# A change to a kernel

A Trainium2 kernel in Tile. Each change is traced through the code before it is run; then its result is given, and at the end why.

## The kernel

This version passes the check below.

~~~python
import math
from contextlib import ExitStack
import concourse.bass as bass
import concourse.tile as tile
from concourse import mybir
from concourse.bass import ts
from concourse.masks import make_identity
from concourse._compat import with_exitstack
F32 = mybir.dt.float32
BF16 = mybir.dt.bfloat16
I32 = mybir.dt.int32
U8 = mybir.dt.uint8
AF = mybir.ActivationFunctionType
ALU = mybir.AluOpType
AX = mybir.AxisListType
PSUM = bass.MemoryType.PSUM
P = 128
FMAX = 3.4028234663852886e38
MAGIC = 12582912.0
LN_EPS = 1e-5
LAG = 30.0
RMS_EPS = 1e-8
QUANT_EPS = 1e-5
@with_exitstack
def layer(
    ctx: ExitStack,
    tc: tile.TileContext,
    x: bass.AP,
    latent_ctx: bass.AP,
    mask: bass.AP,
    ln_x_g: bass.AP,
    ln_x_b: bass.AP,
    ln_l_g: bass.AP,
    ln_l_b: bass.AP,
    q_gamma: bass.AP,
    k_gamma: bass.AP,
    w_q: bass.AP,
    w_kv: bass.AP,
    w_out: bass.AP,
    b_out: bass.AP,
    w1: bass.AP,
    conv_w: bass.AP,
    conv_b: bass.AP,
    w2: bass.AP,
    out: bass.AP,
    behind: bass.AP | None,
):
    nc = tc.nc
    _, NL, D = x.shape
    NX = latent_ctx.shape[1]
    DH = q_gamma.shape[0]
    H = D // DH
    NPAIR = H * DH // P
    ND = D // P
    HID = w1.shape[0]
    NH = HID // P
    NQB = NL // P
    G = 256
    QPG = G // P
    NG = NL // G
    QW = 512
    NU = NL // QW
    NSUB = QW // P
    assert QW == 512 and NSUB * D == NPAIR * QW
    assert D == 256 and NPAIR == 2 and NL % 512 == 0
    x_t = x.rearrange("o (n p) d -> p (o n) d", p=P)
    out_t = out.rearrange("o (n p) d -> p (o n) d", p=P)
    NCB = (NX + P - 1) // P
    NLB = NL // P
    NKB = NCB + NLB
    NK = NKB * P
    const = ctx.enter_context(tc.tile_pool(name="const", bufs=1))
    sm = ctx.enter_context(tc.tile_pool(name="sm", bufs=4))
    ident = const.tile([P, P], F32, name="ident")
    make_identity(nc, ident)
    ident16 = const.tile([P, P], BF16, name="ident16")
    nc.vector.tensor_copy(ident16, ident)
    ones = const.tile([P, P], F32, name="ones")
    nc.gpsimd.memset(ones, 1.0)
    ones16 = const.tile([P, P], BF16, name="ones16")
    nc.vector.memset(ones16, 1.0)
    neg_half = const.tile([P, 2 * H], F32, name="neg_half")
    nc.gpsimd.memset(neg_half, -0.5)
    def inverse_root(x, floor, op, rows, shape, gpsimd=nc.gpsimd):
        gpsimd.tensor_scalar(x, x, floor, None, op)
        e = neg_half[:rows, : shape[-1]] if len(shape) == 1 else neg_half[
            :rows, : shape[0] * shape[1]
        ].rearrange("p (a b) -> p a b", a=shape[0])
        gpsimd.tensor_tensor(x, x, e, ALU.pow)
    wo_sb = const.tile([P, ND, D], F32, name="wo_sb")
    bo_sb = const.tile([P, D], F32, name="bo_sb")
    w1T = const.tile([P, ND, HID], BF16, name="w1T")
    w2T = const.tile([P, NH, D], BF16, name="w2T")
    cw_sb = const.tile([P, NH, 3], F32, name="cw_sb")
    cb_sb = const.tile([P, NH], F32, name="cb_sb")
    w_mean = const.tile([P, 2], F32, name="w_mean")
    maskc = const.tile([P, NCB], F32, name="maskc")
    OFF = 1
    xq_all = const.tile([P, ND, NL + 2 * OFF], BF16, name="xq_all")
    units1 = const.tile([P, NQB], F32, name="units1")
    for edge in (OFF - 1, OFF + NL):
        nc.gpsimd.memset(xq_all[:, :, edge : edge + 1], 0.0)
    q_un = [const.tile([P, NPAIR * QW], F32, name=f"q_un{g}") for g in range(NU)]
    qT = [t.rearrange("p (j q) -> p j q", j=NPAIR) for t in q_un]
    x1 = [q_un[qb // NSUB].rearrange("p (s d) -> p s d", d=D)[:, qb % NSUB, :] for qb in range(NQB)]
    NC = QW // 32
    sel = const.tile([P, NC], F32, name="sel")
    nc.vector.tensor_copy(sel, ident[:, 0:NC])
    for base in (32, 80, 112):
        nc.vector.tensor_tensor(sel, sel, ident[:, base : base + NC], ALU.add)
    second = const.tile([P, 1], F32, name="second")
    nc.vector.memset(second, 0.0)
    for base in (32, 96):
        nc.vector.memset(second[base : base + 32, :], -1.0)
    att = ExitStack()
    keys = att.enter_context(tc.tile_pool(name="keys", bufs=1))
    kT = keys.tile([P, NPAIR, NK], F32, name="kT")
    v_sb = keys.tile([P, NKB, D], F32, name="v_sb")
    if NX % P:
        nc.gpsimd.memset(kT[:, :, NX : NCB * P], 0.0)
        nc.gpsimd.memset(v_sb[:, NCB - 1, :], 0.0)
    mxp = att.enter_context(tc.tile_pool(name="mxp", bufs=1 if behind is None else 2))
    ps_1 = ctx.enter_context(tc.tile_pool(name="ps_1", bufs=1, space=PSUM))
    loop_ps = ExitStack()
    ps_b = loop_ps.enter_context(tc.tile_pool(name="ps_b", bufs=3, space=PSUM))
    ps_o = loop_ps.enter_context(tc.tile_pool(name="ps_o", bufs=1, space=PSUM))
    def big(name):
        return ps_b.tile([P, 2, 512], F32, tag="big", name=name)
    def bank(name, shape, dtype=F32):
        return ps_1.tile(shape, dtype, tag="bank", name=name)
    def halves(hh):
        return slice(hh * DH, (hh + 1) * DH)
    class InOrder:
        def __init__(self, engine):
            self.engine = engine
        def __getattr__(self, name):
            def call(*args, **kwargs):
                return tc.keep_in_program_order(getattr(self.engine, name)(*args, **kwargs))
            return call
    tensor, vector = InOrder(nc.tensor), InOrder(nc.vector)
    scalar, gpsimd = InOrder(nc.scalar), InOrder(nc.gpsimd)
    units = [(g, pr) for g in range(NU) for pr in range(NPAIR)]
    looked = [NCB] if behind is not None else [*range(NCB, NKB), *range(NCB)]
    NLK = len(looked)
    mxs = {}
    if behind is not None:
        near = const.tile([P, len(units)], F32, name="near")
    def raw_scores(u, j, st, start=True):
        g, pr = units[u]
        for hh in range(2):
            tensor.matmul(
                st[:, hh, :], kT[halves(hh), pr, ts(j, P)], qT[g][halves(hh), pr, :],
                start=start, stop=True,
            )
    def look(u, n):
        j = looked[n]
        st = big("sa")
        raw_scores(u, j, st)
        if behind is not None:
            mxs[u] = mxp.tile([P, 1], F32, tag="mxs", name="mxs")
            vector.tensor_reduce(
                mxs[u], st.rearrange("p h q -> p (h q)"), AX.X, ALU.max
            )
            return
        if n == 0:
            mxs[u] = mxp.tile([P, 2, NC, NLK], F32, tag="mxs", name="mxs")
        if j < NCB:
            sg = mxp.tile([P, 2, QW], F32, tag="sg", name="sg")
            scalar.activation(
                sg, st, AF.Identity, bias=maskc[:, j : j + 1]
            )
            st = sg
        vector.tensor_reduce(
            mxs[u][:, :, :, n], st.rearrange("p h (c i) -> p h c i", i=32), AX.X, ALU.max,
            apply_transpose=True,
        )
    shifts = {}
    beats = [*range(NCB, NCB + 4), *range(NCB), *range(NCB + 4, NKB)]
    beats = [beats[i : i + 3] for i in range(0, NKB, 3)]
    first_beat = beats[0]
    def column_maxima(u):
        if behind is not None:
            m = sm.tile([P, P], F32, tag="m4", name="m4", bufs=2)
            vector.tensor_copy(m, mxs.pop(u).to_broadcast([P, P]))
            return m
        m1 = sm.tile([P, 2 * NC], F32, tag="m1", name="m1", bufs=2)
        vector.tensor_reduce(
            m1, mxs.pop(u).rearrange("p h c j -> p (h c) j"), AX.X, ALU.max
        )
        m4 = sm.tile([P, 4, 2 * NC], F32, tag="m4", name="m4", bufs=2)
        vector.tensor_copy(m4, m1.unsqueeze(1).to_broadcast([P, 4, 2 * NC]))
        return m4
    def transpose_maxima(m4):
        tp = bank("tpm", [P, 2, P])
        tensor.transpose(
            tp[:, 0, :], m4 if behind is not None else m4.rearrange("p a b -> p (a b)"), ident
        )
        return tp
    def row_maxima(tp):
        if behind is not None:
            nm = sm.tile([P, 1], F32, tag="nm", name="nm", bufs=2)
            vector.tensor_reduce(nm, tp[:, 0, :], AX.X, ALU.max, negate=True)
            return tp, nm, None
        nm = sm.tile([P, 32], F32, tag="nm", name="nm", bufs=2)
        hi = sm.tile([P, 32], BF16, tag="hi", name="hi", bufs=2)
        for dst in (hi, nm):
            vector.tensor_reduce(
                dst, tp[:, 0, :].rearrange("p (a i) -> p i a", a=4), AX.X, ALU.max,
                negate=True,
            )
        return tp, nm, hi
    def place_maxima(u, tp, nm, hi):
        if behind is not None:
            bias = sm.tile([P, NCB + 1], F32, tag="bias", name="bias", bufs=2)
            vector.tensor_scalar(bias[:, :NCB], maskc, nm, None, ALU.add)
            vector.tensor_copy(bias[:, NCB:], nm)
            shifts[u] = bias
            return
        val = tp[:, 1, :32]
        vector.scalar_tensor_tensor(val, hi, second, nm, ALU.mult, ALU.add)
        rows = sm.tile([P, NC, 32], BF16, tag="rows", name="rows", bufs=2)
        vector.tensor_tensor(
            rows, val.unsqueeze(1).to_broadcast([P, NC, 32]),
            sel.unsqueeze(2).to_broadcast([P, NC, 32]), ALU.mult,
        )
        shifts[u] = rows.rearrange("p c i -> p (c i)")
    with tc.tile_pool(name="pro", bufs=1, side="right") as pro, tc.tile_pool(
        name="pw", bufs=2, side="right"
    ) as pw:
        groups = [(True, a, 4, P) for a in range(0, NL, 512)]
        for a in range(0, NX, 512):
            n = min(512, NX - a)
            groups.append((False, a, n // P, P) if n >= P else (False, a, 1, n))
        order = [0] + list(range(NL // 512, len(groups))) + list(range(1, NL // 512))
        groups = [groups[i] for i in order]
        toks = {}
        def load(i):
            latent, t0, nb, rows = groups[i]
            t = pw.tile([P, 4, D], F32, tag="tok", name="tok", bufs=8)
            if latent:
                nc.sync.dma_start(t, x_t[:, t0 // P : t0 // P + 4, :])
            else:
                nc.sync.dma_start(
                    t[:rows, :nb, :],
                    latent_ctx[0, t0 : t0 + nb * rows, :].rearrange("(b p) d -> p b d", p=rows),
                )
            toks[i] = t
        load(0)
        load(1)
        def column(name, src, engine):
            t = pro.tile([P, ND], F32, name=name)
            engine.dma_start(t, src.rearrange("(c p) -> p c", p=P))
            return t
        def head_column(name, src):
            t = pro.tile([P, 1], F32, name=name)
            for i in range(P // DH):
                nc.sync.dma_start(t[i * DH : (i + 1) * DH, :], src.rearrange("(d o) -> d o", o=1))
            return t
        lg, lb = column("lg", ln_l_g, nc.scalar), column("lb", ln_l_b, nc.scalar)
        wq_sb = pro.tile([P, ND, D], F32, name="wq_sb")
        nc.scalar.dma_start(wq_sb, w_q.rearrange("(c p) o -> p c o", p=P))
        wkv_sb = pro.tile([P, ND, 2 * D], F32, name="wkv_sb")
        nc.scalar.dma_start(wkv_sb, w_kv.rearrange("(c p) o -> p c o", p=P))
        qg, kg = head_column("qg", q_gamma), head_column("kg", k_gamma)
        xg, xb = column("xg", ln_x_g, nc.sync), column("xb", ln_x_b, nc.sync)
        mask8c = pro.tile([P, NCB], U8, name="mask8c")
        nc.gpsimd.memset(mask8c, 0)
        def load_rest():
            for n in range(2, len(groups)):
                load(n)
            full = NX // P
            nc.sync.dma_start(
                mask8c[:, :full], mask[0, : full * P].rearrange("(j p) -> p j", p=P)
            )
            if NX % P:
                nc.sync.dma_start(
                    mask8c[: NX % P, full : full + 1],
                    mask[0, full * P :].rearrange("(p o) -> p o", o=1),
                )
            fetch_weights()
            nc.sync.dma_start(wo_sb, w_out.rearrange("(c p) o -> p c o", p=P))
            nc.sync.dma_start(bo_sb, b_out.rearrange("(o d) -> o d", o=1).to_broadcast([P, D]))
            nc.sync.dma_start(cw_sb, conv_w.rearrange("(c p) o k -> p c (o k)", p=P))
            nc.sync.dma_start(cb_sb, conv_b.rearrange("(c p) -> p c", p=P))
        moments = {}
        def measure(i):
            latent, _, nb, rows = groups[i]
            t = toks[i]
            st = pw.tile([P, 4, 6], F32, tag="st", name="st")
            mv = pw.tile([P, 4, 2], F32, tag="mv", name="mv", bufs=3)
            rs = pw.tile([P, 4], F32, tag="rs", name="rs", bufs=3)
            for b in range(nb):
                vector.bn_stats(st[:rows, b, :], t[:rows, b, :])
            for b in range(nb):
                vector.bn_aggr(mv[:rows, b, :], st[:rows, b, :])
            r, v = rs[:rows, :nb], mv[:rows, :nb, 1]
            if latent:
                vector.tensor_scalar(r, v, 1.0 + LN_EPS, None, ALU.mult)
                inverse_root(r, LN_EPS * LN_EPS, ALU.add, rows, (nb,), gpsimd)
            else:
                vector.tensor_copy(r, v)
                inverse_root(r, LN_EPS, ALU.add, rows, (nb,), gpsimd)
            moments[i] = mv, rs
        def normalize(i):
            _, _, nb, rows = groups[i]
            t = toks[i]
            mv, rs = moments.pop(i)
            for b in range(nb):
                vector.tensor_scalar(
                    t[:rows, b, :], t[:rows, b, :], mv[:rows, b, 0:1], rs[:rows, b : b + 1],
                    ALU.subtract, ALU.mult,
                )
        feats = {}
        def to_features(i):
            latent, _, nb, rows = groups[i]
            g, b_ = (lg, lb) if latent else (xg, xb)
            n = nb * rows
            t = toks.pop(i)
            feats[i] = pw.tile([P, ND, 512], F32, tag="feat", name="feat")
            tp = big("tp")
            for c in range(ND):
                for b in range(nb):
                    tensor.transpose(
                        tp[:, c, b * rows : (b + 1) * rows], t[:rows, b, ts(c, P)],
                        ident[:rows, :rows],
                    )
            for c in range(ND):
                scalar.activation(
                    feats[i][:, c, :n], tp[:, c, :n], AF.Identity,
                    bias=b_[:, c : c + 1], scale=g[:, c : c + 1],
                )
        to_scale, to_place = [], []
        def head_norm(src, nb, rows, gamma, dst):
            raw = pw.tile([P, 2, D], F32, tag="raw", name="raw", bufs=4)
            sq = pw.tile([P, 2, D], F32, tag="sq", name="sq")
            ss = pw.tile([P, 2, H], F32, tag="ss", name="ss", bufs=4)
            scalar.activation(sq[:rows, :nb, :], src, AF.Square, scale=DH ** -0.5)
            scalar.copy(raw[:rows, :nb, :], src)
            vector.tensor_reduce(
                ss[:rows, :nb, :], sq[:rows, :nb, :].rearrange("p b (h d) -> p b h d", d=DH),
                AX.X, ALU.add,
            )
            s = ss[:rows, :nb, :]
            inverse_root(s, RMS_EPS * RMS_EPS, ALU.max, rows, (nb, H), gpsimd)
            def scale():
                raw_h = raw[:rows, :nb, :].rearrange("p b (h d) -> p b h d", d=DH)
                vector.tensor_tensor(
                    raw_h, raw_h, s.unsqueeze(3).to_broadcast([rows, nb, H, DH]), ALU.mult
                )
            def place():
                tp = ps_o.tile([P, NPAIR, 2 * P], F32, tag="ot", name="tph")
                for b in range(nb):
                    for j in range(NPAIR):
                        tensor.transpose(
                            tp[:, j, b * rows : (b + 1) * rows], raw[:rows, b, ts(j, P)],
                            ident[:rows, :rows],
                        )
                scalar.activation(dst, tp[:, :, : nb * rows], AF.Copy, scale=gamma)
            to_scale.append(scale)
            to_place.append(place)
        def project_kv(j, nb, rows, feat, c0):
            kv = big("kv")
            for b in range(nb):
                for c in range(ND):
                    tensor.matmul(
                        kv[:rows, b, :], feat[:, c, c0 + b * rows : c0 + (b + 1) * rows],
                        wkv_sb[:, c, :], start=(c == 0), stop=(c == ND - 1),
                    )
            head_norm(
                kv[:rows, :nb, :D], nb, rows, kg, kT[:, :, j * P : j * P + nb * rows]
            )
            scalar.copy(v_sb[:rows, j : j + nb, :], kv[:rows, :nb, D:])
        def project_q(qb, feat, c0):
            qp = big("qp")[:, :, :D]
            for b in range(2):
                for c in range(ND):
                    tensor.matmul(
                        qp[:, b, :], feat[:, c, c0 + b * P : c0 + (b + 1) * P], wq_sb[:, c, :],
                        start=(c == 0), stop=(c == ND - 1),
                    )
            g, s = divmod(qb, NSUB)
            head_norm(qp, 2, P, qg, qT[g][:, :, s * P : (s + 2) * P])
        def parts(i):
            latent, t0, nb, rows = groups[i]
            feat = feats.pop(i)
            for b in range(0, nb, 2):
                if latent:
                    yield lambda b=b: project_q(t0 // P + b, feat, b * P)
                n = min(2, nb - b)
                j = t0 // P + b + (NCB if latent else 0)
                yield lambda j=j, n=n, b=b: project_kv(j, n, rows, feat, b * P)
        w_parts = [[], []]
        def fetch_weights():
            for i, w in enumerate((w1, w2)):
                src = w.rearrange("(k a p) d -> p k a d", p=P, k=2)
                for k in range(2):
                    t = pro.tile([P, 4 * D], F32, name=f"w_sb{i}{k}")
                    nc.sync.dma_start(t.rearrange("p (a d) -> p a d", d=w.shape[1]), src[:, k])
                    w_parts[i].append(t)
        def weight_steps(i):
            part = pro.tile([P, 2], F32, name=f"part{i}")
            wr = pro.tile([P, 1], F32, name=f"wr{i}")
            wi = pro.tile([P, NH * D], BF16, name=f"wi{i}")
            wm = w_mean[:, i : i + 1]
            for k, f in enumerate(w_parts[i]):
                vector.tensor_reduce(
                    part[:, k : k + 1], f, AX.X, ALU.add, apply_absolute_value=True
                )
            yield
            tot = bank("tot", [P, 1])
            for k in range(2):
                tensor.matmul(tot, ones, part[:, k : k + 1], start=(k == 0), stop=(k == 1))
            vector.tensor_scalar(wm, tot, 1.0 / (D * HID), QUANT_EPS, ALU.mult, ALU.max)
            vector.reciprocal(wr, wm)
            yield
            for k, f in enumerate(w_parts[i]):
                vector.tensor_scalar(f, f, wr, MAGIC, ALU.mult, ALU.add)
                vector.tensor_scalar(f, f, MAGIC + 1.0, MAGIC - 1.0, ALU.min, ALU.max)
                vector.tensor_scalar(wi[:, ts(k, 4 * D)], f, -MAGIC, None, ALU.add)
                yield
            w3 = wi.rearrange("p (a d) -> p a d", d=(w1, w2)[i].shape[1])
            for k in range(ND):
                tp = big("tpw")[:, 0, :].bitcast(BF16).rearrange("p (n r) -> p n r", n=NH)
                for n in range(NH):
                    tensor.transpose(
                        tp[:, n, :], w3[:, n, ts(k, P)] if i == 0 else w3[:, k, ts(n, P)], ident16
                    )
                if i == 0:
                    vector.tensor_copy(w1T[:, k, :], tp.rearrange("p n r -> p (n r)"))
                else:
                    vector.tensor_copy(w2T[:, :, ts(k, P)], tp)
                yield
        weight_work = [step for i in range(2) for step in [weight_steps(i)] * 6]
        maxima_work = []
        if NLK == 1:
            box = {}
            maxima_work += [
                lambda: look(0, 0), lambda: box.update(m=column_maxima(0)),
                lambda: box.update(m=transpose_maxima(box["m"])),
                lambda: place_maxima(0, *row_maxima(box["m"])),
            ]
        measure(0)
        normalize(0)
        to_features(0)
        measure(1)
        load_rest()
        for i in range(len(groups)):
            pieces = list(parts(i))
            for n, part in enumerate(pieces):
                part()
                if len(to_scale) > 1:
                    to_scale.pop(0)()
                if (i, n) == (0, 0):
                    vector.tensor_scalar(qg, qg, DH ** -0.5, None, ALU.mult)
                    normalize(1)
                elif i and weight_work:
                    next(weight_work.pop(0))
                if n == (i == 0):
                    if i + 1 < len(groups):
                        to_features(i + 1)
                    if i + 2 < len(groups):
                        measure(i + 2)
                if len(to_place) > 2:
                    to_place.pop(0)()
                if (i, n) == (2, 0):
                    vector.tensor_scalar(maskc, mask8c, FMAX, -FMAX, ALU.mult, ALU.add)
                if i > 1 and maxima_work:
                    maxima_work.pop(0)()
                if n == len(pieces) - 1 and i + 2 < len(groups):
                    normalize(i + 2)
        early = []
        while to_scale:
            to_scale.pop(0)()
        for step in weight_work:
            next(step)
        if NLK == 1:
            for j in first_beat:
                st = big("st")
                raw_scores(0, j, st)
                early.append(st)
                if len(early) > 1 and to_place:
                    to_place.pop(0)()
        while to_place:
            to_place.pop(0)()
        if NLK > 1:
            for n in range(NLK):
                look(0, n)
            place_maxima(0, *row_maxima(transpose_maxima(column_maxima(0))))
    plan = {}
    FRONT, MID, END, LATE = range(4)
    def at(k, call, when):
        plan.setdefault((k, when), []).append(call)
    def quant_scales(amax, n, vector=nc.vector):
        vector.tensor_scalar(amax, amax, QUANT_EPS, None, ALU.max)
        sc = sm.tile([P, QPG], F32, tag="qsc", name="qsc")
        vector.reciprocal(sc[:, :n], amax)
        vector.tensor_scalar(sc[:, :n], sc[:, :n], 127.0, None, ALU.mult)
        return sc
    def product_units(amax, i):
        vector.tensor_scalar(amax, amax, w_mean[:, i : i + 1], 1.0 / 127.0, ALU.mult, ALU.mult)
    def as_rows(cols, n):
        cm = sm.tile([P, QPG, P], F32, tag="cm", name="cm", bufs=2)
        for i in range(n):
            gpsimd.tensor_scalar(cm[:, i, :], ones, cols[:, i : i + 1], None, ALU.mult)
        return cm
    def repeat_rows(tp, cm):
        for i in range(QPG):
            tensor.transpose(tp[:, i, :], cm[:, i, :], ident)
    wk = ctx.enter_context(tc.tile_pool(name="wk", bufs=1, side="right"))
    ptp = ctx.enter_context(tc.tile_pool(name="ptp", bufs=6, side="right"))
    acp = ctx.enter_context(tc.tile_pool(name="acp", bufs=2, side="right"))
    with att:
        def scores(u, j):
            st = big("st")
            if behind is not None:
                raw_scores(u, j, st)
                return st
            rows = shifts[u]
            for hh in range(2):
                tensor.matmul(
                    st[:, hh, :], ones16[halves(hh), :], rows[halves(hh), :],
                    start=True, stop=False,
                )
            raw_scores(u, j, st, start=False)
            return st
        def exponential(u, j, st):
            pt = ptp.tile([P, 2, QW], F32, tag="pt", name="pt")
            if behind is not None:
                i = min(j, NCB)
                bias = shifts[u][:, i : i + 1]
            else:
                bias = maskc[:, j : j + 1] if j < NCB else 0.0
            scalar.activation(pt, st, AF.Exp, bias=bias)
            return pt
        def attend(u, j, pt, ot, first, last):
            g, pr = units[u]
            for hh in range(2):
                h = 2 * pr + hh
                tensor.matmul(
                    ot[halves(hh), :], v_sb[:, j, h * DH : (h + 1) * DH], pt[:, hh, :],
                    start=first, stop=last,
                )
        def add_dma(dst, src, first):
            if first:
                gpsimd.dma_start(dst, src)
            else:
                gpsimd.dma_start(dst, src, accum_op=ALU.add)
        def add_up(u, b, n, pt, sums):
            acc, acd, acv = sums
            if (n == 0 or (n == 1 and b % 2)) and (u < len(units) - 1 or b < NB - 3):
                i = 3 * (b // 2) + b % 2 + n
                add_dma(sums[i % 2], pt, i < 2)
            elif b == 0 and n == 1:
                vector.tensor_copy(acv, pt)
            else:
                vector.tensor_tensor(acv, acv, pt, ALU.add)
        def finish_unit(k, u, sums, dst):
            box = {}
            acc, acd, acv = sums
            end = u == len(units) - 1
            def join(part):
                vector.tensor_tensor(acv, acv, part, ALU.add)
            def denominators():
                box["dn"] = bank("dn", [P, QW])
                sum_rows(box["dn"], [acv])
            def divide():
                box["r"] = wk.tile([P, QW], F32, tag="r", name="r")
                vector.reciprocal(box["r"], box["dn"])
                vector.tensor_tensor(dst, dst, box["r"], ALU.mult)
            at(k - 2 if end else k + 1, lambda: join(acc), FRONT)
            at(k - 1 if end else k + 2, lambda: join(acd), FRONT)
            if not end:
                at(k + 2, denominators, MID)
                at(k + 2, divide, END)
                at(k + 3, lambda: compare(u, box["r"]), END)
        def sum_rows(dn, terms):
            for n, term in enumerate(terms):
                for hh in range(2):
                    tensor.matmul(
                        dn[halves(hh), :], ones[:, :DH], term[:, hh, :],
                        start=(n == 0), stop=(n == len(terms) - 1),
                    )
        def compare(u, r):
            if behind is None:
                return
            within = wk.tile([P, QW], BF16, tag="within", name="within")
            vector.tensor_scalar(within, r, math.exp(LAG), None, ALU.is_le)
            vector.scalar_tensor_tensor(within, r, math.exp(-LAG), within, ALU.is_ge, ALU.mult)
            vector.tensor_reduce(near[:, u : u + 1], within, AX.X, ALU.min)
        def block_steps(qb, oT, sub, po):
            box = {}
            def project_out():
                box["po"] = po()
                for c in range(ND):
                    tensor.matmul(
                        box["po"], oT[:, c, ts(sub, P)], wo_sb[:, c, :],
                        start=(c == 0), stop=(c == ND - 1),
                    )
            def residual():
                vector.tensor_tensor(x1[qb], box["po"], x1[qb], ALU.add)
                st = sm.tile([P, 6], F32, tag="st3", name="st3")
                box["mv"] = sm.tile([P, 2], F32, tag="mv3", name="mv3")
                vector.bn_stats(st, x1[qb])
                vector.bn_aggr(box["mv"], st)
            def inverse_deviation():
                inverse_root(box["mv"][:, 1:2], LN_EPS, ALU.add, P, (1,), gpsimd)
            def normalize():
                box["y"] = wk.tile([P, D], F32, tag="y", name="y")
                vector.tensor_scalar(
                    box["y"], x1[qb], box["mv"][:, 0:1], box["mv"][:, 1:2], ALU.subtract, ALU.mult
                )
                vector.tensor_reduce(
                    units1[:, qb : qb + 1], box["y"], AX.X, ALU.max, apply_absolute_value=True
                )
                box["sc"] = quant_scales(units1[:, qb : qb + 1], 1, vector)
            def quantize():
                vector.tensor_scalar(box["y"], box["y"], box["sc"][:, 0:1], None, ALU.mult)
                box["yq"] = wk.tile([P, D], BF16, tag="yq", name="yq", bufs=2)
                vector.tensor_scalar(box["yq"], box["y"], MAGIC, -MAGIC, ALU.add, ALU.add)
            def transpose():
                t0 = OFF + qb * P
                tp = bank("tpy", [P, 2, P])
                yT = tp[:, 0, :].bitcast(BF16).rearrange("p (c t) -> p c t", c=ND)
                for c in range(ND):
                    tensor.transpose(yT[:, c, :], box["yq"][:, ts(c, P)], ident16)
                tensor.transpose(tp[:, 1, :], box["cm"][:, 0, :], ident)
                scalar.copy(xq_all[:, :, t0 : t0 + P], yT)
                scalar.copy(ib_all[:, 1 + qb * P : 1 + (qb + 1) * P], tp[:, 1, :])
            def bias():
                gpsimd.tensor_tensor(x1[qb], x1[qb], bo_sb, ALU.add)
            def unit_row():
                product_units(units1[:, qb : qb + 1], 0)
                box["cm"] = as_rows(units1[:, qb : qb + 1], 1)
            return (
                bias, project_out, residual, inverse_deviation, normalize, quantize, unit_row,
                transpose,
            )
        def finish_block(k, *args):
            steps = block_steps(*args, lambda: bank("po", [P, D]))
            for n, call in zip((-1, 0, 0, 1, 2, 2, 2, 3), steps):
                at(k + n, call, MID if call is steps[1] else END)
        fp = att.enter_context(tc.tile_pool(name="fp", bufs=1 if behind is None else 2))
        ib_all = fp.tile([P, NL + 2], F32, name="ib_all", bufs=1)
        for edge in (0, NL + 1):
            nc.gpsimd.memset(ib_all[:, edge : edge + 1], 0.0)
        NP = NH // 2
        NC2 = NH // 2
        groups_ = [{} for _ in range(NG)]
        chunk = {}
        where = {
            "ph": big, "py": lambda: big("py")[:, 0, :D],
            "t": lambda: fp.tile([P, G, NC2], F32, tag="t", name="t", bufs=3),
        }
        def hidden(s):
            g, c = s // NP, s % NP * 2
            ph = where["ph"]("ph")
            for j in range(2):
                for k in range(ND):
                    tensor.matmul(
                        ph[:, j, : G + 2], w1T[:, k, ts(c + j, P)],
                        xq_all[:, k, OFF - 1 + g * G : OFF + 1 + g * G + G], start=(k == 0), stop=(k == ND - 1),
                    )
            chunk[s] = {"ph": ph}
        def dequantize(s):
            t0 = s // NP * G
            h = fp.tile([P, 2, G + 2], F32, tag="h", name="h", bufs=2)
            vector.tensor_tensor(
                h, chunk[s]["ph"][:, :, : G + 2],
                ib_all[:, t0 : t0 + G + 2].unsqueeze(1).to_broadcast([P, 2, G + 2]), ALU.mult,
            )
            chunk[s]["h"] = h
        def taps(s):
            c = s % NP * 2
            h = chunk[s]["h"]
            pre = fp.tile([P, 2, G], F32, tag="pre", name="pre", bufs=3)
            side = fp.tile([P, 3, G], F32, tag="side", name="side")
            chunk[s].update(pre=pre, side=side)
            for n, j, tap in ((1, 1, 0), (2, 1, 2), (0, 0, 0)):
                scalar.activation(
                    side[:, n, :], h[:, j, tap : G + tap], AF.Copy,
                    scale=cw_sb[:, c + j, tap : tap + 1],
                )
            for j in range(2):
                vector.tensor_scalar(
                    pre[:, j, :], h[:, j, 1 : G + 1], cw_sb[:, c + j, 1:2], cb_sb[:, c + j : c + j + 1],
                    ALU.mult, ALU.add,
                )
        def last_tap(s):
            c = s % NP * 2
            h, pre, side = chunk[s]["h"], chunk[s]["pre"], chunk[s]["side"]
            gpsimd.tensor_tensor(side[:, 1, :], side[:, 1, :], side[:, 2, :], ALU.add)
            vector.scalar_tensor_tensor(
                pre[:, 0, :], h[:, 0, 2 : G + 2], cw_sb[:, c, 2:3], pre[:, 0, :], ALU.mult, ALU.add
            )
            gpsimd.tensor_tensor(pre, pre, side[:, 0:2, :], ALU.add)
        def silu(s):
            g, c = s // NP, s % NP * 2
            if c % NC2 == 0:
                groups_[g].setdefault("t", []).append(where["t"]())
            t = groups_[g]["t"][-1][:, :, c % NC2 : c % NC2 + 2]
            scalar.activation(t.rearrange("p t c -> p c t"), chunk.pop(s)["pre"], AF.Silu)
        def diagonals(n):
            t = acp.tile([P, 2, QW], F32, tag="ac", name="dg", bufs=3).rearrange("p h q -> p (h q)")
            for i in range(6):
                c, tap = 4 * n + 2 * (i // 3), i % 3
                gpsimd.tensor_scalar(t[:, ts(i, P)], ident, cw_sb[:, c, tap : tap + 1], None, ALU.mult)
                chunk[c, tap] = t[:, ts(i, P)]
        def end_taps(s):
            c = s % NP * 2
            h = chunk[s]["h"]
            pre = fp.tile([P, 2, G], F32, tag="pre", name="pre", bufs=3)
            side = fp.tile([P, 3, G], F32, tag="side", name="side")
            chunk[s].update(pre=pre, side=side)
            scalar.activation(
                pre[:, 1, :], h[:, 1, 1 : G + 1], AF.Identity,
                bias=cb_sb[:, c + 1 : c + 2], scale=cw_sb[:, c + 1, 1:2],
            )
            scalar.activation(side[:, 1, :], h[:, 1, 0:G], AF.Copy, scale=cw_sb[:, c + 1, 0:1])
        def end_convolve(s):
            c = s % NP * 2
            for tap in range(3):
                tensor.matmul(
                    chunk[s]["ph"][:, 0, :G], chunk[c, tap], chunk[s]["h"][:, 0, tap : G + tap],
                    start=(tap == 0), stop=(tap == 2),
                )
        def end_last_tap(s):
            c = s % NP * 2
            h, pre, side = chunk[s]["h"], chunk[s]["pre"], chunk[s]["side"]
            vector.scalar_tensor_tensor(
                pre[:, 1, :], h[:, 1, 2 : G + 2], cw_sb[:, c + 1, 2:3], pre[:, 1, :],
                ALU.mult, ALU.add,
            )
            gpsimd.tensor_tensor(pre[:, 1, :], pre[:, 1, :], side[:, 1, :], ALU.add)
        def end_silu(s, j):
            g, c = s // NP, s % NP * 2
            if c % NC2 == 0 and j == 0:
                groups_[g].setdefault("t", []).append(where["t"]())
            t = groups_[g]["t"][c // NC2][:, :, c % NC2 + j]
            if j == 0:
                scalar.activation(t, chunk[s]["ph"][:, 0, :G], AF.Silu, bias=cb_sb[:, c : c + 1])
            else:
                scalar.activation(t, chunk.pop(s)["pre"][:, 1, :], AF.Silu)
        def magnitudes(g, i):
            b = groups_[g]
            m = fp.tile([P, G], F32, tag="m", name="m", bufs=2)
            vector.tensor_reduce(m, b["t"][i], AX.X, ALU.max, apply_absolute_value=True)
            if i:
                vector.tensor_tensor(m, m, b["m"], ALU.max)
            b["m"] = m
        def columns(g):
            b = groups_[g]
            b["tp"] = bank("tpa", [P, QPG, P])
            for i in range(QPG):
                tensor.transpose(b["tp"][:, i, :], b["m"][:, ts(i, P)], ident)
        def scales(g):
            b = groups_[g]
            b["unit"] = sm.tile([P, QPG], F32, tag="am2", name="am2")
            vector.tensor_reduce(b["unit"], b.pop("tp"), AX.X, ALU.max)
            sc = quant_scales(b["unit"], QPG, vector)
            b["cm"] = as_rows(sc, QPG)
            product_units(b["unit"], 1)
        def scales_spread(g):
            tb = bank("tpb", [P, QPG, P])
            repeat_rows(tb, groups_[g].pop("cm"))
            groups_[g]["tb"] = fp.tile([P, G], F32, tag="tb", name="tb")
            scalar.copy(groups_[g]["tb"], tb.rearrange("p i t -> p (i t)"))
        def rounding(g, i):
            b = groups_[g]
            t = b["t"][i]
            vector.tensor_tensor(
                t, t, b["tb"].unsqueeze(2).to_broadcast([P, G, NC2]), ALU.mult
            )
            if i == 0:
                b["hq"] = fp.tile([P, G, NH], BF16, tag="hq", name="hq", bufs=1)
            vector.tensor_scalar(b["hq"][:, :, ts(i, NC2)], t, MAGIC, -MAGIC, ALU.add, ALU.add)
        def product(g, i):
            b = groups_[g]
            py = where["py"]()
            for c in range(NH):
                tensor.matmul(
                    py, b["hq"][:, ts(i, P), c], w2T[:, c, :], start=(c == 0), stop=(c == NH - 1)
                )
            qb = g * QPG + i
            res = fp.tile([P, D], F32, tag="res", name="res")
            vector.scalar_tensor_tensor(
                res, py, b["unit"][:, i : i + 1], x1[qb], ALU.mult, ALU.add
            )
            nc.sync.dma_start(out_t[:, qb, :], res)
        def feed_forward(g, k, slots, pace=2):
            for n in range(slots):
                s, t = g * NP + n, k + n * pace
                for m, call in (
                    (-1, hidden), (-1, dequantize), (0, taps), (1, last_tap), (3, silu),
                ):
                    at(t + m, lambda call=call, s=s: call(s), LATE)
                if n % 2:
                    at(t + 4, lambda n=n: magnitudes(g, n // 2), LATE)
            if slots < NP:
                return
            t = k + NP * pace
            for m, call in (
                (3, columns), (3, scales), (4, scales_spread), (4, lambda g: rounding(g, 0)),
                (5, lambda g: rounding(g, 1)), (6, lambda g: product(g, 0)),
                (6, lambda g: product(g, 1)),
            ):
                at(t + m, lambda call=call: call(g), LATE)
        NB = len(beats)
        AHEAD = NB - 4 if NLK > 1 else 1
        pts = {}
        def unit_beat(k):
            u, b = divmod(k, NB)
            return (u, b, beats[b]) if u < len(units) else (u, b, [])
        for j in beats[0]:
            pts[0, j] = exponential(0, j, early.pop(0) if early else scores(0, j))
        for g, k in enumerate((30, 48, 56, 68)):
            feed_forward(g, k, NP)
        feed_forward(4, 76, 1)
        at(NB * len(units) - 6, lambda: diagonals(0), LATE)
        at(NB * len(units) - 2, lambda: diagonals(1), LATE)
        oT = mx = ot = sums = None
        for k in range(len(units) * NB):
            u, b, blocks = unit_beat(k)
            v, _, following = unit_beat(k + 1)
            g, pr = units[u]
            ahead = u + 1 < len(units)
            if b == 0:
                if pr == 0:
                    oT = wk.tile([P, NPAIR, QW], F32, tag="oT", name="oT", bufs=2)
                ot = ps_o.tile([P, QW], F32, tag="ot", name="ot")
                sums = [
                    acp.tile([P, 2, QW], F32, tag=t[:2], name=t, bufs=b_)
                    for t, b_ in (("acc", 3), ("acd", 3), ("vec", 2))
                ]
                finish_unit(k + NB, u, sums, oT[:, pr, :])
            if b == NB - 1 and pr == NPAIR - 1:
                nc.sync.dma_start(
                    q_un[g].rearrange("p (s d) -> p s d", d=D), x_t[:, ts(g, NSUB), :]
                )
            for call in plan.pop((k, FRONT), []):
                call()
            for n, j in enumerate(blocks):
                if ahead or b < NB - 1:
                    add_up(u, b, n, pts[u, j], sums)
            last_pts = [pts[u, j] for j in blocks]
            for j in following:
                pts[v, j] = exponential(v, j, scores(v, j))
            if ahead:
                for n in range(NLK):
                    if n * AHEAD // NLK == b:
                        look(u + 1, n)
                if b == AHEAD:
                    mx = column_maxima(u + 1)
            if ahead and b == AHEAD + 2:
                mx = transpose_maxima(mx)
                place_maxima(u + 1, *row_maxima(mx))
            for call in plan.pop((k, MID), []):
                call()
            for n, j in enumerate(blocks):
                attend(u, j, pts.pop((u, j)), ot, (b, n) == (0, 0), (b, n) == (NB - 1, len(blocks) - 1))
            if b == NB - 1:
                vector.tensor_copy(oT[:, pr, :], ot)
            for call in plan.pop((k, END), []):
                call()
            if b == NB - 1 and pr == NPAIR - 1 and ahead:
                for sub in range(NSUB):
                    finish_block(k + 5 + sub, g * NSUB + sub, oT, sub)
            for call in plan.pop((k, LATE), []):
                call()
        loop_ps.close()
        ps_h = att.enter_context(tc.tile_pool(name="ps_h", bufs=2, space=PSUM))
        ps_y = att.enter_context(tc.tile_pool(name="ps_y", bufs=3, space=PSUM))
        def y_bank(name):
            return ps_y.tile([P, QW], F32, tag="y", name=name)
        where.update(
            ph=lambda name: ps_h.tile([P, 2, 512], F32, tag="ph", name=name),
            py=lambda: y_bank("py")[:, :D],
            t=lambda: ptp.tile([P, 2, QW], F32, tag="pt", name="t").rearrange(
                "p h q -> p (h q)"
            ).rearrange("p (t c) -> p t c", c=NC2),
        )
        BIAS, PO, RESIDUAL, INVERSE, NORM, QUANT, ROW, TURN = range(8)
        dn = y_bank("dn")
        r = wk.tile([P, QW], F32, tag="r", name="r")
        sum_rows(dn, [*last_pts, sums[2]])
        def divide_part(sub):
            part = oT[:, NPAIR - 1, ts(sub, P)]
            vector.reciprocal(r[:, ts(sub, P)], dn[:, ts(sub, P)])
            vector.tensor_tensor(part, part, r[:, ts(sub, P)], ALU.mult)
        pos = {}
        def po(sub):
            if sub % 2 == 0:
                pos[sub // 2] = y_bank("po")
            return pos[sub // 2][:, ts(sub % 2, D)]
        steps = [
            block_steps(NQB - NSUB + sub, oT, sub, lambda sub=sub: po(sub)) for sub in range(NSUB)
        ]
        def run(sub, *names):
            for n in names:
                steps[sub][n]()
        def head(i):
            if i == 0:
                for sub in range(2):
                    divide_part(sub)
                    run(sub, PO)
                run(0, RESIDUAL, INVERSE)
            if i in (1, 2):
                divide_part(i + 1)
                run(i + 1, PO)
            if 1 <= i <= NSUB:
                run(i - 1, NORM, QUANT, ROW)
                if i < NSUB:
                    run(i, RESIDUAL, INVERSE)
        rest = [call for key in sorted(plan) for call in plan.pop(key)]
        slots = list(range(4 * NP + 1, NG * NP))
        N = len(slots)
        def tick(i):
            if 0 <= i - 2 < N:
                end_silu(slots[i - 2], 1)
            if 0 <= i - 1 < N:
                end_silu(slots[i - 1], 0)
            if i < N:
                dequantize(slots[i])
            if 0 <= i - 1 < N:
                end_last_tap(slots[i - 1])
            if i < N:
                end_taps(slots[i])
            for g in range(4, NG):
                n = i - ((g - 4) * NP - 1)
                if n == 4:
                    magnitudes(g, 0)
                if n == 6:
                    magnitudes(g, 1)
                    columns(g)
                    scales(g)
                if n == 7:
                    scales_spread(g)
                if n == 8:
                    rounding(g, 0)
                    rounding(g, 1)
                    product(g, 0)
                    product(g, 1)
            if i + 1 < N:
                hidden(slots[i + 1])
            if i < N:
                end_convolve(slots[i])
            if 1 <= i <= NSUB:
                run(i - 1, TURN)
        for sub in range(NSUB):
            run(sub, BIAS)
        hidden(slots[0])
        for i in range(N + 6):
            head(i)
            tick(i)
            if i >= 2 and rest:
                rest.pop(0)()
            if i == N:
                compare(len(units) - 1, r)
        assert not rest
    if behind is not None:
        worst = sm.tile([P, 1], F32, tag="worst", name="worst")
        nc.vector.tensor_reduce(worst, near, AX.X, ALU.min)
        nc.vector.tensor_scalar(worst, worst, 0.5, None, ALU.is_lt)
        many = bank("many", [P, 1])
        nc.tensor.matmul(many, ones, worst, start=True, stop=True)
        nc.vector.tensor_copy(behind, many)
@with_exitstack
def kernel_body(ctx: ExitStack, tc: tile.TileContext, *args: bass.AP):
    flags = ctx.enter_context(tc.tile_pool(name="flags", bufs=1))
    behind = flags.tile([P, 1], I32, name="behind")
    layer(tc, *args, behind)
    count = tc.nc.values_load(behind[0:1, 0:1], min_val=0, max_val=P)
    with tc.If(count > 0):
        layer(tc, *args, None)
_INS = [
    'x', 'ctx_1024', 'mask_BxS2_bk0',
    'L0_xattn_ln_x_g', 'L0_xattn_ln_x_b', 'L0_xattn_ln_l_g', 'L0_xattn_ln_l_b',
    'L0_xattn_q_gamma', 'L0_xattn_k_gamma', 'L0_xattn_W_q', 'L0_xattn_W_kv', 'L0_xattn_W_out',
    'L0_xattn_b_out', 'L0_ffn_w1', 'L0_ffn_conv_w', 'L0_ffn_conv_b', 'L0_ffn_w2',
]
_OUTS = [((1, 2048, 256), 'float32')]
def kernel(**inputs):
    import numpy as _np
    import concourse.bacc as _bacc
    import concourse.tile as _tile
    from concourse import mybir as _mybir
    from concourse.bass_utils import run_bass_kernel_spmd as _run
    nc = _bacc.Bacc("TRN2", target_bir_lowering=False, num_devices=1)
    arrays, args = {}, []
    for name in _INS:
        a = _np.ascontiguousarray(inputs[name])
        arrays[f"in_{name}_dram"] = a
        args.append(nc.dram_tensor(f"in_{name}_dram", a.shape, _mybir.dt.from_np(a.dtype), kind="ExternalInput").ap())
    for i, (shape, dtype) in enumerate(_OUTS):
        dt = _mybir.dt.from_np(_np.dtype(dtype))
        args.append(nc.dram_tensor(f"out_{i}_dram", shape, dt, kind="ExternalOutput").ap())
    with _tile.TileContext(nc) as tc:
        kernel_body(tc, *args)
    r = _run(nc, [arrays], core_ids=[0])
    got = tuple(r.results[0][f"out_{i}_dram"] for i in range(len(_OUTS)))
    return got[0]
~~~

## The check

Each version is built for the chip and then run in the instruction-level simulator with its race detector on. The run must end, and the outputs must be finite and agree with the reference within bounds. A version can fail by a data race, a semaphore race, a deadlock, NaN or inf, wrong values, a read of memory that it has not written, or a refusal by the build. The simulator fills memory that was never written with NaN and refuses most reads of bytes that still belong to an earlier tile. Tile gives a tile its slot at its first write; tiles of one tag take their slots in the order in which the code first writes them, while other ready work may be reordered; a deadlock over slots is found when the kernel is built.

## Change 1, to the kernel above

~~~diff
--- before.py
+++ after.py
@@ -491,13 +491,12 @@
     def at(k, call, when):
         plan.setdefault((k, when), []).append(call)
     def quant_scales(amax, n, vector=nc.vector):
-        vector.tensor_scalar(amax, amax, QUANT_EPS, None, ALU.max)
+        vector.tensor_scalar(amax, amax, QUANT_EPS, 1.0 / 127.0, ALU.max, ALU.mult)
         sc = sm.tile([P, QPG], F32, tag="qsc", name="qsc")
         vector.reciprocal(sc[:, :n], amax)
-        vector.tensor_scalar(sc[:, :n], sc[:, :n], 127.0, None, ALU.mult)
         return sc
     def product_units(amax, i):
-        vector.tensor_scalar(amax, amax, w_mean[:, i : i + 1], 1.0 / 127.0, ALU.mult, ALU.mult)
+        vector.tensor_scalar(amax, amax, w_mean[:, i : i + 1], None, ALU.mult)
     def as_rows(cols, n):
         cm = sm.tile([P, QPG, P], F32, tag="cm", name="cm", bufs=2)
         for i in range(n):
@@ -699,47 +698,30 @@
                 groups_[g].setdefault("t", []).append(where["t"]())
             t = groups_[g]["t"][-1][:, :, c % NC2 : c % NC2 + 2]
             scalar.activation(t.rearrange("p t c -> p c t"), chunk.pop(s)["pre"], AF.Silu)
-        def diagonals(n):
-            t = acp.tile([P, 2, QW], F32, tag="ac", name="dg", bufs=3).rearrange("p h q -> p (h q)")
-            for i in range(6):
-                c, tap = 4 * n + 2 * (i // 3), i % 3
+        def diagonals(n, tag):
+            t = acp.tile([P, 2, QW], F32, tag=tag, name="dg", bufs={"ac": 3, "ve": 2}[tag])
+            t = t.rearrange("p h q -> p (h q)")
+            for i in range(8):
+                c, tap = divmod(8 * n + i, 3)
                 gpsimd.tensor_scalar(t[:, ts(i, P)], ident, cw_sb[:, c, tap : tap + 1], None, ALU.mult)
                 chunk[c, tap] = t[:, ts(i, P)]
-        def end_taps(s):
-            c = s % NP * 2
-            h = chunk[s]["h"]
-            pre = fp.tile([P, 2, G], F32, tag="pre", name="pre", bufs=3)
-            side = fp.tile([P, 3, G], F32, tag="side", name="side")
-            chunk[s].update(pre=pre, side=side)
-            scalar.activation(
-                pre[:, 1, :], h[:, 1, 1 : G + 1], AF.Identity,
-                bias=cb_sb[:, c + 1 : c + 2], scale=cw_sb[:, c + 1, 1:2],
-            )
-            scalar.activation(side[:, 1, :], h[:, 1, 0:G], AF.Copy, scale=cw_sb[:, c + 1, 0:1])
         def end_convolve(s):
             c = s % NP * 2
-            for tap in range(3):
-                tensor.matmul(
-                    chunk[s]["ph"][:, 0, :G], chunk[c, tap], chunk[s]["h"][:, 0, tap : G + tap],
-                    start=(tap == 0), stop=(tap == 2),
-                )
-        def end_last_tap(s):
-            c = s % NP * 2
-            h, pre, side = chunk[s]["h"], chunk[s]["pre"], chunk[s]["side"]
-            vector.scalar_tensor_tensor(
-                pre[:, 1, :], h[:, 1, 2 : G + 2], cw_sb[:, c + 1, 2:3], pre[:, 1, :],
-                ALU.mult, ALU.add,
-            )
-            gpsimd.tensor_tensor(pre[:, 1, :], pre[:, 1, :], side[:, 1, :], ALU.add)
-        def end_silu(s, j):
+            for j in range(2):
+                for tap in range(3):
+                    tensor.matmul(
+                        chunk[s]["ph"][:, j, :G], chunk[c + j, tap], chunk[s]["h"][:, j, tap : G + tap],
+                        start=(tap == 0), stop=(tap == 2),
+                    )
+        def end_silu(s):
             g, c = s // NP, s % NP * 2
-            if c % NC2 == 0 and j == 0:
+            if c % NC2 == 0:
                 groups_[g].setdefault("t", []).append(where["t"]())
-            t = groups_[g]["t"][c // NC2][:, :, c % NC2 + j]
-            if j == 0:
-                scalar.activation(t, chunk[s]["ph"][:, 0, :G], AF.Silu, bias=cb_sb[:, c : c + 1])
-            else:
-                scalar.activation(t, chunk.pop(s)["pre"][:, 1, :], AF.Silu)
+            for j in range(2):
+                scalar.activation(
+                    groups_[g]["t"][c // NC2][:, :, c % NC2 + j], chunk[s]["ph"][:, j, :G], AF.Silu,
+                    bias=cb_sb[:, c + j : c + j + 1],
+                )
         def magnitudes(g, i):
             b = groups_[g]
             m = fp.tile([P, G], F32, tag="m", name="m", bufs=2)
@@ -764,13 +746,18 @@
             repeat_rows(tb, groups_[g].pop("cm"))
             groups_[g]["tb"] = fp.tile([P, G], F32, tag="tb", name="tb")
             scalar.copy(groups_[g]["tb"], tb.rearrange("p i t -> p (i t)"))
-        def rounding(g, i):
+        def scaling(g, i, engine):
             b = groups_[g]
             t = b["t"][i]
-            vector.tensor_tensor(
+            engine.tensor_tensor(
                 t, t, b["tb"].unsqueeze(2).to_broadcast([P, G, NC2]), ALU.mult
             )
-            if i == 0:
+        def rounding(g, i, scale=True):
+            b = groups_[g]
+            t = b["t"][i]
+            if scale:
+                scaling(g, i, vector)
+            if "hq" not in b:
                 b["hq"] = fp.tile([P, G, NH], BF16, tag="hq", name="hq", bufs=1)
             vector.tensor_scalar(b["hq"][:, :, ts(i, NC2)], t, MAGIC, -MAGIC, ALU.add, ALU.add)
         def product(g, i):
@@ -815,8 +802,8 @@
         for g, k in enumerate((30, 48, 56, 68)):
             feed_forward(g, k, NP)
         feed_forward(4, 76, 1)
-        at(NB * len(units) - 6, lambda: diagonals(0), LATE)
-        at(NB * len(units) - 2, lambda: diagonals(1), LATE)
+        for n, (k, tag) in enumerate(((7, "ac"), (5, "ve"), (2, "ac"))):
+            at(NB * len(units) - k, lambda n=n, tag=tag: diagonals(n, tag), LATE)
         oT = mx = ot = sums = None
         for k in range(len(units) * NB):
             u, b, blocks = unit_beat(k)
@@ -914,37 +901,34 @@
         slots = list(range(4 * NP + 1, NG * NP))
         N = len(slots)
         def tick(i):
-            if 0 <= i - 2 < N:
-                end_silu(slots[i - 2], 1)
             if 0 <= i - 1 < N:
-                end_silu(slots[i - 1], 0)
+                end_silu(slots[i - 1])
             if i < N:
                 dequantize(slots[i])
-            if 0 <= i - 1 < N:
-                end_last_tap(slots[i - 1])
-            if i < N:
-                end_taps(slots[i])
             for g in range(4, NG):
                 n = i - ((g - 4) * NP - 1)
-                if n == 4:
+                if n == 3:
                     magnitudes(g, 0)
-                if n == 6:
+                if n == 5:
                     magnitudes(g, 1)
                     columns(g)
                     scales(g)
+                if n == 6:
+                    scales_spread(g)
+                    scaling(g, 0, gpsimd)
                 if n == 7:
-                    scales_spread(g)
-                if n == 8:
-                    rounding(g, 0)
                     rounding(g, 1)
-                    product(g, 0)
-                    product(g, 1)
+                    rounding(g, 0, False)
             if i + 1 < N:
                 hidden(slots[i + 1])
             if i < N:
                 end_convolve(slots[i])
             if 1 <= i <= NSUB:
                 run(i - 1, TURN)
+            for g in range(4, NG):
+                if i == (g - 4) * NP + 6:
+                    product(g, 0)
+                    product(g, 1)
         for sub in range(NSUB):
             run(sub, BIAS)
         hidden(slots[0])
~~~

### Trace

1. The diff, hunk by hunk.
 - `quant_scales` folds 1/127 into `amax` and drops the 127 multiply. `product_units` drops its 1/127.
 - `diagonals(n, tag)` now makes 8 diagonals per tile, in `acp` tags "ac" (3 slots) and "ve" (2 slots).
 - `end_taps` and `end_last_tap` go. `end_convolve` and `end_silu` handle both halves of `ph`.
 - `scaling(g, i, engine)` is split out of `rounding`, and the tag "hq" tile (1 slot) is made by whichever rounding comes first.
 - The plan holds three `diagonals` calls, at the loop's end minus 7, 5 and 2.
 - `tick` moves magnitudes, scales, spread, rounding and product of groups 4 to 7 one tick earlier, puts `scaling(g, 0, gpsimd)` at n == 6, and places `product` after `end_convolve`.

2. Sizes. `w_sb` is [P, 4*D] for half of w1, so HID = 1024, NH = 8, NP = 4 and NC2 = 4. NL = 2048 gives NG = 8 and NU = 4, with 8 units. NX is not printed, but NB can be fixed from the passing schedule. Group 0's `hidden` runs at beat 29 LATE and reads one token of block 2. Block 2's `transpose` runs at (2NB-1)+5+2+3 = 2NB+9, so NB <= 10. If NB were 9, the leftover calls from beat 72 on would be 18 for group 3 (1+3+5 chunk calls, 2 magnitudes, 7 tail calls) plus 5 for slot 16, so 23. The final loop pops at most 19 (i = 2..20) before `assert not rest`. A smaller NB leaves more. Hence NB = 10 and the main loop covers beats 0..79.

3. Scales. Before: sc = 127/max(a, eps), unit = max(a, eps)*w/127. After: amax = max(a, eps)/127, sc = 1/amax, unit = amax*w. These are equal up to rounding. Both callers run `product_units` after `quant_scales`, so the 1/127 is present once. The operand in `vector.tensor_scalar(amax, amax, QUANT_EPS, 1.0 / 127.0, ALU.max, ALU.mult)` is an ordinary two-immediate form on SBUF. This closes.

4. Diagonals. `divmod(8 * n + i, 3)` for n = 0..2 covers 0..23, that is (0,0) to (7,2): every channel and tap. 8*128 = 1024 columns fill the tile exactly. Could a slot still be held by a tile that dies later?
 - Tag "ac" at beat 73: unit 6's `acc` and `acd` are joined at 71 and 72 FRONT. Unit 7's `acc` starts at 70 and its `acd` at 71 after the join, so one slot is free at 73.
 - Tag "ve" at beat 75: unit 6's `acv` was last read by `denominators` at 72 MID, while unit 7's `acv` holds the other slot. One is free.
 - Tag "ac" at beat 78 LATE: `join(acc)` of unit 7 ran at 78 FRONT, which frees the third slot.
 All three releases come earlier in program order, so no cycle arises. Each diagonal is written before the first `end_convolve` reads it.

5. Convolution in `ph`. `dequantize` reads both banks of `ph` into `h`; then `end_convolve` writes `ph[:, j, :G]` with `start=(tap == 0)`. Each j lies in its own 2 KiB bank (512 fp32), so the `start` of one half cannot clear the other's bits, and the hidden group in each bank had already stopped. The Trainium skill's PSUM page says a first matmul clears only its own bank and quadrants. At tick i, `end_silu(slots[i - 1])` precedes `hidden(slots[i + 1])`, so two "ph" slots suffice. Bias `cb_sb` and centre tap are both applied: all three taps are in the matmuls and the bias is in the activation. No consumer of the removed `pre`/`side` remains in this phase; slot 16 uses the ordinary `silu` at beat 79.

6. Magnitudes. Slots are 17..31, N = 15. Group 4: `magnitudes(4, 0)` at i = 2 needs slots 16 and 17, done by tick 1. `magnitudes(4, 1)` at i = 4 needs 18 and 19, finished at ticks 2 and 3. Group 7: i = 16 needs slot 31, whose `end_silu` is at tick 15. The last product is at i = 18, inside range(21). `scaling(g, 0, gpsimd)` reads `t` and `tb`, both SBUF, so GpSimd may access them. `scales_spread` writes `tb` before it in the same tick.

7. Leftover work against "hq". `rest = [call for key in sorted(plan) ...]` holds the calls at beats 80 and later. For `feed_forward(3, 68)`, t = 76: (80) `scales_spread(3)` and `rounding(3, 0)`, (81) `rounding(3, 1)`, (82) `product(3, 0)` and `product(3, 1)`. Slot 16's last call, `silu`, is at 79. That makes five entries. They are popped by `if i >= 2 and rest: rest.pop(0)()`, after `tick(i)`:
 - i=2 spread, i=3 rounding 0, i=4 rounding 1, i=5 product(3, 0), i=6 product(3, 1).
 `b["hq"] = fp.tile(..., tag="hq", name="hq", bufs=1)` has one slot. Group 3's `hq` is written at i=3 and last read by `product(3, 1)` after tick 6.

8. When is group 4's `hq` first written? For g = 4, n = i + 1. Before the change, n == 8 meant i = 7, after the last pop. Now n == 7 means i = 6: `rounding(4, 1)` creates and writes the new `hq` inside `tick(6)`. Also inside `tick(6)`, `if i == (g - 4) * NP + 6` holds for g = 4, so `product(4, 0)` and `product(4, 1)` are issued. Only afterwards does `rest.pop(0)()` run `product(3, 1)`.

9. Can reordering rescue it? The matmuls go through `tensor = InOrder(nc.tensor)`, which calls `tc.keep_in_program_order`. So on TensorE the order is product(4, 0), product(4, 1), product(3, 1). The chain is then:
 - the vector write of group 4's `hq` waits for the slot, that is for group 3's `hq` to be released by all its readers;
 - the last of those readers is `product(3, 1)` on TensorE;
 - it stands behind `product(4, 0)`, which reads `b["hq"]` of group 4;
 - that waits for the vector write.
 This cycle does not depend on timing. The pool's default of 2 slots in the first layer does not help, since `bufs=1` is given on the tile itself.

10. Other groups. Group 5 rounds at i = 10, after group 4's products at i = 6, and groups 6 and 7 likewise are 4 ticks apart. Tag "tb": `scales_spread(4)` at i = 5 follows `rounding(3, 1)` at i = 4, so it needs no later reader. Tag "pt" takes 7 tiles over 6 slots, and the seventh comes at tick 14, long after group 4 is finished. Only the group 3 to 4 hand-over of "hq" fails.

11. Weighing. Arithmetic, diagonals, PSUM reuse and GpSimd scaling close. The one-tick advance makes group 4's `hq` overlap group 3's in a single-slot tag, with the releasing reader behind the waiting one in a fixed TensorE order. The forecast is a deadlock over slots, found while the kernel is built, before any value is computed.

Verdict before the run: it deadlocks (chance of passing: 4 in 100).

### Result

The version deadlocked.

~~~text
DeadlockException: Deadlock detected!
Tile hq_4210 (needed by I-4211, InstTensorScalarPtr from kernel.py::138) is waiting for a slot of tag 'hq' (without tag= or offset=, a tile's tag is its name) of pool 'fp' (bufs=1); all of that tag's slots are held by hq_4118.
If the tiles on a line above must be live at the same time, raise bufs= for their tag or give some of them another tag.
  line 980, in kernel: with _tile.TileContext(nc) as tc:
~~~

## Trying a fix

Step 9's cycle is the fault: hq_4210, first written by I-4211, is group 4's `hq` from `rounding(4, 1)`; hq_4118 is group 3's, held for `product(3, 1)`. A repair must issue that product before `tick(6)`; popping `rest` from i = 1 does so and keeps the earlier ticks.

~~~diff
--- before.py
+++ after.py
@@ -936,5 +936,5 @@
             head(i)
             tick(i)
-            if i >= 2 and rest:
+            if i >= 1 and rest:
                 rest.pop(0)()
             if i == N:
~~~

The five pops now fall at i = 1 to 5, so `product(3, 1)` is issued before `tick(6)` writes group 4's `hq`. The new risk is in shared PSUM tags. At i = 1 the "bank" tile comes after the first `TURN`, whose readers are already issued; at i = 4 all "po" tiles in tag "y" have been read. Group 3's `cm` is released earlier. What remains is a second fault hidden by the build stop, such as a race or wrong values. Chance of passing: 88 in 100.

The patched version passed the check.

The run confirms that the build gets past the slot wait and that the outputs agree; it did not go on a chip. The patch cures the fault for the check: it adds no wait and takes back no line of the change, only moving all five leftover calls one tick earlier. Group 3's `scales_spread` and roundings now follow ticks 1 to 3 in place of ticks 2 to 4. The try said that a repair must issue `product(3, 1)` before `tick(6)`, which is stricter than the rule: it is enough that the product stands before `product(4, 0)` in the TensorE order, and a second slot for `hq`, as the message suggests, would also break the cycle where SBUF has room. The code shows no second one-slot hand-over to mend.

## Why change 1 failed

The rule, from the kernel's code and the build's message, is that the last reader of a one-slot tile must not stand behind a reader of its successor on an engine kept in program order. The message gives the slot wait alone; the TensorE order comes from `keep_in_program_order`. Before the change, `n == 8` put group 4's rounding at i = 7, one tick after the last leftover call, and that gap protected the slot.

On a chip. The build stops while the instructions are being ordered, so no program exists and nothing reaches a chip.

The trace in hindsight. Steps 7 to 9 decided it, and their recount holds: five leftover calls, with the last one popped after `tick(6)`. The deadlock came in the tag that was forecast.

Step 2 rested on an unprinted NX and bounded NB through the passing schedule; the bounds recount to 10. The patched version keeps the new diagonals, the convolution in `ph` and the GpSimd scaling, so its pass supports steps 3 to 6 in the simulator, though no run tested those hunks alone.

To carry over. When a software-pipelined stage is moved a tick earlier, list the leftover calls drained beside it and check that the last reader of each one-slot tile is issued before the next tile's readers on an engine kept in program order.
